# A change to a kernel

A Trainium2 kernel in raw Bass. Each change is traced through the code before it is run; then its result is given, and at the end why.

## The inputs

From the reference program:

~~~python
kernel_name = 'mk_conv_attn_hybrid_d2_conv_nchw128_r2_8d187c'
~~~

The reference program's inputs, by name, type and shape:

~~~text
x: float32 [4, 64, 32, 32]
L0_conv_gamma: float32 [64]
L0_conv_beta: float32 [64]
L0_conv_W_in: float32 [256, 64]
L0_conv_conv_w: float32 [128, 1, 4]
L0_conv_conv_b: float32 [128]
L0_conv_W_x: float32 [36, 128]
L0_conv_W_dt: float32 [128, 4]
L0_conv_b_dt: float32 [128]
L0_conv_A_log: float32 [128, 16]
L0_conv_D_skip: float32 [128]
L0_conv_W_out: float32 [64, 128]
L0_conv_W_p: float32 [64, 64]
L0_conv_b_p: float32 [64]
L0_conv_s1: float32 [1]
L0_conv_s2: float32 [1]
L1_attn_Wq: float32 [64, 64]
L1_attn_Wk: float32 [64, 64]
L1_attn_Wv: float32 [64, 64]
L1_ffn_ffn_w1: float32 [33, 19, 64, 256]
L1_ffn_ffn_b1: float32 [33, 19, 256]
L1_ffn_ffn_w2: float32 [33, 19, 256, 64]
L1_ffn_ffn_b2: float32 [33, 19, 64]
L1_ffn_wq: float32 [33, 19, 64, 64]
L1_ffn_wk: float32 [33, 19, 64, 64]
L1_ffn_wv: float32 [33, 19, 64, 64]
L1_ffn_wo: float32 [33, 19, 64, 64]
L1_ffn_attn_mask: bool [33, 19]
L1_ffn_ffn_mask: bool [33, 19]
~~~

## The kernel

This version passes the check below. Parts that the changes do not touch are left out, as marked.

~~~python
import concourse.bass as bass
from concourse import mybir
from contextlib import ExitStack
FP32 = mybir.dt.float32
BF16 = mybir.dt.bfloat16
I32 = mybir.dt.int32
U32 = mybir.dt.uint32
U8 = mybir.dt.uint8
ALU = mybir.AluOpType
ACT = mybir.ActivationFunctionType
AX = mybir.AxisListType
B, C, L = 4, 64, 1024
DI, NS, DR = 128, 16, 4
NSEQ = 2 * B
NSTEP, NOPS, HID = 33, 19, 256
XW = L + 4
HALF = 512
# ... lines 18 to 20 left out
SCALE = float(C) ** -0.5
IDN, PAIR, CEN, MEAN, CAUS, SELV, IOTA, PERM = 0, 128, 256, 384, 512, 640, 672, 744
CONSTW = PERM + C
MASKW = -(-NSTEP * NOPS // 4)
def atleast(eng, sem, value):
    if not isinstance(value, int) or value > 0:
        eng.wait_ge(sem, value)
# ... lines 28 to 30 left out
class Attention:
    GRP = T2C // 128
    def __init__(self, nc, ctx, w, causal, bufs=None):
        tag = "l1_" if causal else "ex_"
        def sb(name, shape):
            return ctx.enter_context(nc.sbuf_tensor(tag + name, shape, FP32))
        def ps(name, shape):
            return ctx.enter_context(nc.psum_tensor(tag + name, shape, FP32))
        def sem(name):
            return ctx.enter_context(nc.semaphore(tag + name))
# ... lines 41 to 54 left out
        self.turned, self.pts_dve, self.pts_act = sem("turned"), sem("pts_dve"), sem("pts_act")
# ... lines 56 to 58 left out
        for sem, count in counts:
            eng.sem_inc(sem, count)
    def prime_pe(self, pe):
        for sem, count in ((self.q_full, 4), (self.k_full, 4), (self.v_full, 4), (self.s_full, 2 * self.GRP),
                           (self.turned, 4 * self.GRP), (self.o_full, self.GRP)):
            pe.sem_inc(sem, count)
    def prime_act(self, act):
        for sem, count in ((self.q_out, 4), (self.v_act, 2), (self.p_done, 2 * self.GRP), (self.pts_act, 2 * self.GRP), (self.rb_out, self.GRP)):
            act.sem_inc(sem, count)
    def prime_dve(self, dve):
        for sem, count in ((self.k_out, 4), (self.v_dve, 2), (self.nm_done, 2 * self.GRP), (self.pts_dve, 2 * self.GRP),
                           (self.rc_done, self.GRP), (self.o_out, self.GRP)):
# ... lines 71 to 88 left out
        return sum(len(self.halves(v)) for v in range(g)) if self.causal else 2 * g
# ... lines 90 to 103 left out
    def pe_project_v(self, pe, k, src, wv, quads):
        nc = self.nc
        for m in quads:
            atleast(pe, (self.v_dve, self.v_act)[m % 2], 2 * k + m // 2)
            for j in range(4):
                g = 4 * m + j
                last = nc.tensor.matmul((self.ob, self.rb)[m % 2][:, j * 128:(j + 1) * 128],
                                        src[:, g * 128:(g + 1) * 128], wv[:, :], start=True, stop=True)
            last.then_inc(self.v_full, 1)
    def act_project(self, act, k, chunks):
        for c in chunks:
            act.wait_ge(self.q_full, 4 * k + c + 1)
            self.nc.scalar.activation(self.qt[:, c * HALF:(c + 1) * HALF], self.pt[:, 0:HALF], ACT.Copy,
                                      scale=SCALE).then_inc(self.q_out, 1)
# ... lines 118 to 132 left out
    def pe_scores(self, pe, k, g):
# ... lines 134 to 138 left out
        for a in range(0, plain, HALF):
            m = min(HALF, plain - a)
            for r in range(2):
                rows = slice(C * r, C * r + C)
                last = nc.tensor.matmul(self.s[r][:, o + a:o + a + m], self.qt[rows, g * 128:(g + 1) * 128],
# ... lines 144 to 146 left out
        if self.causal:
            for r in range(2):
                rows = slice(C * r, C * r + C)
# ... lines 150 to 154 left out
    def pe_turn(self, pe, k, g, r):
        nc = self.nc
        pe.wait_ge(self.p_done, 2 * (self.GRP * k + g) + r + 1)
        if g == 0 and r == 0 and not self.causal:
            pe.wait_ge(self.q_out, 4 * k + 4)
            pe.wait_ge(self.k_out, 4 * k + 4)
        for h, (a, m) in enumerate(self.halves(g)):
            if r == 0 and not (self.small(g) and self.small(g - 1)):
                atleast(pe, self.pts_act, self.evacs_done(k, g))
            if r == 0 and self.small(g - 1):
                atleast(pe, self.pts_dve, self.evacs_done(k, g))
            if r == 1 and self.small(g):
                atleast(pe, self.pts_act, self.evacs_done(k, g))
            if r == 1 and not self.small(g):
                pe.wait_ge(self.pts_dve, self.evacs_done(k, g) + len(self.halves(g)))
            o = self.turn_start(g, r)
            for j in range(a, a + m, 128):
                last = nc.tensor.transpose(self.pt[:, o + j:o + j + 128], self.p[g % 2][r][:, j:j + 128],
                                           self.w["cst"][:, IDN:IDN + 128])
            last.then_inc(self.turned, 1)
    def pe_values(self, pe, k, g, early=None):
        nc, p, bank = self.nc, g // 8, (self.ob, self.rb)[g % 2]
# ... lines 177 to 191 left out
        for j in range(n):
            for r in range(2):
                last = nc.tensor.matmul(bank[C * r:C * r + C, 0:128], self.vv[:, p * 8 + j, r, :],
# ... lines 195 to 225 left out
    def dve_turned(self, dve, k, g):
        for h, (a, m) in enumerate(self.halves(g)):
            dve.wait_ge(self.turned, self.turns_done(k, g, 0) + h + 1)
            atleast(dve, self.o_full, self.GRP * k + g - 1)
            self.nc.vector.tensor_copy(self.pts[g % 2][0][:, a:a + m], self.pt[:, a:a + m]).then_inc(self.pts_dve, 1)
# ... lines 231 to 270 left out
        bank = (self.ob, self.rb)[g % 2]
# ... lines 272 to 297 left out
def build_all(nc, w, inp, scr, out):
    ctx = ExitStack()
    with ctx:
        def sb(name, shape, dt=FP32):
            return ctx.enter_context(nc.sbuf_tensor(name, shape, dt))
        def ps(name, shape):
# ... lines 304 to 313 stand in the diff
        gate = [gate_all[:, i * L:(i + 1) * L] for i in range(2)]
        dt_all = sb("dt_all", [DI, 2 * L])
        dt = [dt_all[:, i * L:(i + 1) * L] for i in range(2)]
        dtu_all = sb("dtu_all", [DI, 2 * L])
        dtu = [dtu_all[:, i * L:(i + 1) * L] for i in range(2)]
        yg = [sb(f"yg_{i}", [DI, L]) for i in range(2)]
        bcs = [sb(f"bcs_{i}", [128, HALF]) for i in range(2)]
# ... lines 321 to 331 stand in the diff
        b_full, dbu_done, da_done, scan_done = sem("b_full"), sem("dbu_done"), sem("da_done"), sem("scan_done")
        pooled_done, hc_done, hc_used = sem("pooled_done"), sem("hc_done"), sem("hc_used")
        y_free, xm_done = sem("y_free"), sem("xm_done")
        px_full = [sem(f"px_full{h}") for h in range(2)]
        px_free = [sem(f"px_free{h}") for h in range(2)]
        u_done, bc_done = sem("u_done"), sem("bc_done")
# ... lines 338 to 343 stand in the diff
        ident, xs = w["cst"][:, IDN:IDN + 128], w["xs"]
        def half(h):
# ... lines 346 to 357 stand in the diff
        def full(s, piece):
            if s == 0:
                return {X: 1, DT: 2, ADD: 3}[piece]
            return 3 + 5 * (s - 1) + outs_before(s - 1) + piece
        def bc_at(s, h):
            return px[h][:, :] if s else pb[1][:, h * HALF:(h + 1) * HALF]
# ... lines 364 to 367 left out
        def freed(s):
            return 1 + 2 * (s - 1) + outs_before(s - 1) if s else 0
        def freed_out(b):
            return freed(2 * b + 3) + 2 if b < B - 1 else freed(NSEQ)
        cst = w["cst"]
        nat = gate[1][:, :].rearrange("p (s c) -> p s c", c=128)
        NCA, NCB, NBC, NO, NP_, NQ, NK, NV = range(8)
# ... lines 375 to 383 left out
        stats, mv = sb("stats", [128, 2, 2, 6]), sb("mv", [128, 2, 2])
        gm, gdev, grs = sb("gm", [128, 2]), sb("gdev", [128, 2]), sb("grs", [128, 2])
        z0, zn = [dbu[p] for p in range(2)], [hh[p] for p in range(2)]
        sq, sd = [dt[1], u2[1]], [dtu[1], yg[1]]
        aff = [[hc[0], hc[1]], [dt[1], dtu[1]]]
# ... lines 389 to 399 stand in the diff
            sem("gsd_done"), sem("grs_done"), sem("z0_done"), sem("dev_done"), sem("sq_done"), sem("var_done"))
        sd_done, rs_done, zn_done, lo_set, hi_set, aff_done = (
            sem("sd_done"), sem("rs_done"), sem("zn_done"), sem("lo_set"), sem("hi_set"), sem("aff_done"))
        xs_in = [sem(f"xs_in{s}") for s in range(NSEQ)]
# ... lines 404 to 414 left out
        at = Attention(nc, ctx, w, True, bufs)
# ... lines 416 to 450 left out
        wa = [store[:, 128 * i:128 * i + 128] for i in range(4)]
        w1, w2 = store[:, 512:512 + HID], store[:, 768:896].rearrange("p (m c) -> p m c", m=2)
        b1, b2 = store[:, 896:898], store[:, 898:899]
        row, top, idx = store[0:1, 900:932], store[0:1, 932:940], store[0:1, 940:948].bitcast(U32)
        nxt, nxt_i, word = store[0:1, 948:949], store[0:1, 949:950].bitcast(I32), store[0:1, 952:956].bitcast(I32)
        zh = [[[t[:, m * HALF:(m + 1) * HALF] for m in range(2)] for t in pair] for pair in ((hc[1], hc[2]), (cc[2], cc[3]))]
        token = da[2][:, 0:130]
# ... lines 458 to 461 left out
        zeroed, att_loaded, hid_loaded, ffn_loaded = sem("ex_zeroed"), sem("att_loaded"), sem("hid_loaded"), sem("ffn_loaded")
        row_full, pick, word_done, word_read = sem("row_full"), sem("pick"), sem("word_done"), sem("word_read")
        wo_full, h_att, z1_full, zh_act, zh_dve, z2_full, h_ffn = (
# ... lines 465 to 471 stand in the diff
        def run(eng, attend, feed, select=None):
            word_regs = [eng.alloc_register(f"word{i}") for i in range(4)]
# ... lines 474 to 508 left out
        def pe_x(pe, s, h):
            atleast(pe, px_free[h], freed(s))
            if s == 0:
# ... lines 512 to 519 stand in the diff
        def pe_bc(pe, s, h):
            pe.wait_ge(u_done, 2 * s + h + 1)
            if s:
                pe.wait_ge(g_done, 2 * (s - 1) + h + 1)
            else:
                pe.wait_ge(turn_out, len(turns))
            nc.tensor.matmul(bc_at(s, h), w["wbc"][:, :], u2[s % 2][:, half(h)], start=True, stop=True,
                             skip_group_check=True).then_inc(px_full[h] if s else bc0_full[h], 1)
        def pe_dt(pe, s, h):
# ... lines 529 to 534 stand in the diff
            pe.wait_ge(ln_done, 2 * s + h + 1)
            nc.tensor.matmul(px[h][:, :], ident, ex[:, half(h)], start=False, stop=False, skip_group_check=True)
            nc.tensor.matmul(px[h][:, :], ident, rl[:, half(h)], start=False, stop=True,
                             skip_group_check=True).then_inc(px_full[h], 1)
        def pe_gate(pe, q, h):
            if q < LAST:
# ... lines 541 to 553 stand in the diff
                pe.wait_ge(bc_done, 2 * q + 2)
            atleast(pe, scan_done, u - 1)
            for h in range(2):
                last = nc.tensor.matmul(pb[u % 2][:, half(h)], cst[part(h), SELV + n:SELV + n + 1].broadcast_to((C, 128)),
                                        bcs[q % 2][part(h), :], start=True, stop=True)
            last.then_inc(b_full, 1)
        def pe_sum(pe, u):
# ... lines 561 to 567 stand in the diff
                for t in range(2):
                    last = nc.tensor.matmul(py[part(t), half(r)], ident[part(r), part(r)], hc[u % NHC][part(r), half(t)],
                                            start=(n == 0), stop=(n == NS - 1), skip_group_check=True)
                last.then_inc(hc_used, 1)
        def pe_skip(pe, q):
            for r in range(2):
                for t in range(2):
                    nc.tensor.matmul(py[part(t), half(r)], w["dskd"][part(r), part(r)], u2[q % 2][part(r), half(t)],
                                     start=False, stop=False, skip_group_check=True)
# ... lines 577 to 582 stand in the diff
                for h in range(2):
                    at, rows = (s * B + b) * XW + 3 + h * HALF + h, slice(C * h, C * h + C)
                    to = part(b % 2)
                    nc.tensor.matmul(px[h][to, :], w["skip"][rows, s, to], xs[rows, at:at + HALF], start=(s == 0), stop=False, skip_group_check=True)
        def pe_out_late(pe, b):
            to = part(b % 2)
            for r in range(2):
                pe.wait_ge(y_free, 2 * (2 * b + 1) + r + 1)
                for s in range(2):
                    for t in range(2):
                        last = nc.tensor.matmul(px[t][to, :], w["wo"][part(t), part(r)], yg[s][part(t), half(r)],
                                                start=False, stop=(r == 1 and s == 1), skip_group_check=True)
                        if r == 1 and s == 1:
                            last.then_inc(px_full[t], 1)
# ... lines 597 to 603 left out
        WDT = len(early)
# ... lines 605 to 609 left out
        def pe_turn(pe, n):
            if n == 0:
                pe.wait_ge(scaled, 4)
            if n == 2:
                pe.wait_ge(vec_in, 16 * 6)
            if n == 3:
                pe.wait_ge(act_w_in, 16 * 8)
            if n == WDT + 1:
                pe.wait_ge(mixed_done, 7)
            atleast(pe, turn_out, n - 1)
            if n == WDT:
                pe.wait_ge(turn_out, 4)
                nc.tensor.matmul(turn_at(n), nat_x, wdtT, start=True, stop=True).then_inc(turned, 1)
                return
            src, rows, to, _ = turns[n]
            if n == len(turns) - 1:
                pe.wait_ge(s_spread, 2)
            nc.tensor.transpose(turn_at(n, to.shape), src, cst[0:rows, IDN:IDN + rows]).then_inc(turned, 1)
# ... lines 628 to 630 left out
        def pe_dev(pe, p, h):
            pe.wait_ge(z0_done, 2 * p + h + 1)
            nc.tensor.matmul(dev_at[p][h], cst[:, CEN:CEN + 128], z0[p][:, half(h)], start=True, stop=True).then_inc(dev_done, 1)
# ... lines 634 to 675 left out
        def pe_v(pe, m):
            pe.wait_ge(zq_done, 2 * (m // 2) + 2)
            for j in range(4):
                g = 4 * m + j
                last = nc.tensor.matmul(v_at[m][:, j * 128:(j + 1) * 128], zq[:, g * 128:(g + 1) * 128], w["wv1"][:, :],
# ... lines 681 to 745 left out
        def pe_hidden(pe, k, ka, c):
            pe.wait_ge(h_ffn, NCH * (k - 1) + NCH)
            pe.wait_ge(h_att, NCH * (ka - 1) + c + 1)
            for m, used in ((0, zh_act), (1, zh_dve)):
                for r in range(2):
                    pe.wait_ge(used, 2 * (NCH * k + c) + r - 1)
                    rows = slice(C * r, C * r + C)
# ... lines 753 to 756 left out
        def pe_feed(pe, k, ka, e, n, b):
            pe.wait_ge(hid_loaded, HID_LOADS * k + HID_LOADS)
            pe_hidden(pe, k, ka, 0)
            for c in range(NCH):
# ... lines 761 to 770 left out
                for m, made in ((0, zh_act), (1, zh_dve)):
                    pe.wait_ge(made, 2 * (NCH * k + c) + 2)
                    for r in range(2):
                        last = nc.tensor.matmul(py[C * r:C * r + C, col(c % 2)], w2[:, m, :], zh[c % 2][r][m],
                                                start=(m == 0), stop=(m == 1), skip_group_check=True)
                last.then_inc(z2_full, 1)
# ... lines 777 to 780 left out
        def _(pe):
            ea.prime_pe(pe)
# ... lines 783 to 795 stand in the diff
                pe_turn(pe, n)
            for h in range(2):
                pe_x(pe, 0, h)
            for n in range(WDT + 5, len(turns)):
                pe_turn(pe, n)
# ... lines 801 to 803 left out
                pe_bc(pe, 0, h)
            pe_late(pe)
# ... lines 806 to 811 stand in the diff
            pe.wait_ge(sd_done, 4)
            pe_b(pe, 0)
            for u in range(UNITS):
# ... lines 815 to 842 stand in the diff
            pe_sum(pe, UNITS - 2)
            pe_scores(pe, 0)
            pe_sum(pe, UNITS - 1)
            pe_out_late(pe, B - 1)
            at.pe_turn(pe, 0, 0, 0)
# ... lines 848 to 947 left out
        def act_gate(act, q, h):
            act.wait_ge(px_full[h], full_gate(q))
            atleast(act, y_free, 2 * (q - 2) + h + 1)
            nc.scalar.activation(gate[q % 2][:, half(h)], px[h][:, :], ACT.Silu).then_inc(g_done, 1)
        def act_exp(act, u):
# ... lines 953 to 957 left out
            if pooled(u):
                if u == 1:
                    act.wait_ge(bc_done, 2)
# ... lines 961 to 972 stand in the diff
            nc.scalar.activation(w["xm2"][r:r + C, at:at + HALF], px[h][r:r + C, :], ACT.Copy).then_inc(xm_done, 1)
            act.wait_ge(xm_done, 2 * b + h + 1)
            act.sem_inc(px_free[h], 1)
# ... lines 976 to 981 left out
        def act_mid_exp(act, call, c):
            act.wait_ge(ln_sd, nth(call, c) + 1)
            nc.scalar.activation(sd_at(c), sd_at(c), ACT.Exp, scale=-0.5).then_inc(ln_rs, 1)
# ... lines 985 to 1056 left out
        def _(act):
# ... lines 1058 to 1106 left out
            for piece in (act_dt, act_one, act_bc, act_ln):
                for h in range(2):
# ... lines 1109 to 1114 stand in the diff
            for h in range(2):
                act_dt_out(act, 0, h)
            act.wait_ge(small_done, 1)
# ... lines 1118 to 1144 stand in the diff
                act_q(act, c)
            for r in range(2):
                at.act_exp(act, 0, 0, r)
            for h in range(2):
                act_out(act, B - 1, h)
# ... lines 1150 to 1206 left out
        def dve_dtu(dve, s, h):
            dve.wait_ge(dt_done, 2 * s + h + 1)
            if s >= 2:
                dve.wait_ge(pooled_done, NP * (s - 1))
            if s == 1:
                for v in (5, 7):
                    dve.wait_ge(xs_in[v], 32)
            nc.vector.tensor_tensor(dtu[s % 2][:, half(h)], px[h][:, :], u2[s % 2][:, half(h)], ALU.mult).then_inc(dtu_done, 1)
            dve.wait_ge(dtu_done, 2 * s + h + 1)
            dve.sem_inc(px_free[h], 1)
        def dve_unit(dve, u):
            q, n = divmod(u, NS)
            if n == 0:
                dve.wait_ge(dtu_done, 2 * q + 2)
            if pooled(u):
# ... lines 1222 to 1234 stand in the diff
            for h in range(2):
                dve.wait_ge(hc_used, 2 * NS * (q + 1) - 1 + h)
# ... lines 1237 to 1239 left out
                nc.vector.tensor_tensor(yg[q % 2][:, half(h)], py[:, half(h)], gate[q % 2][:, half(h)], ALU.mult).then_inc(y_free, 1)
        def dve_turned(dve, n):
            to, by = (w["wdt"][:, :], 1.0) if n == WDT else turns[n][2:]
            dve.wait_ge(turned, n + 1)
            nc.vector.tensor_scalar(to, turn_at(n, to.shape), by, None, ALU.mult).then_inc(turn_out, 1)
# ... lines 1245 to 1250 left out
        def dve_group(dve, p):
            here = slice(p, p + 1)
            dve.wait_ge(pair_done, p + 1)
            nc.vector.tensor_tensor(gdev[:, here], mv[:, p, 0:1], pg[p][:, 0:1], ALU.subtract).then_inc(gn_chain, 1)
            nc.vector.tensor_copy(gm[:, here], pg[p][:, 0:1]).then_inc(gn_chain, 1)
            dve.wait_ge(gn_chain, 3 * p + 1)
            nc.vector.scalar_tensor_tensor(gdev[:, here], gdev[:, here], gdev[:, here], pg[p][:, 1:2], ALU.mult, ALU.add).then_inc(gn_chain, 1)
        def dve_normed(dve, p, h):
            dve.wait_ge(grs_done, p + 1)
            dve.wait_ge(gn_chain, 3 * p + 3)
            at = p * L + h * HALF
            nc.vector.tensor_scalar(z0[p][:, half(h)], w["xst"][:, at:at + HALF], gm[:, p:p + 1], grs[:, p:p + 1],
                                    ALU.subtract, ALU.mult).then_inc(z0_done, 1)
# ... lines 1264 to 1302 left out
        def finish(dve, g):
            here, temp = slice(g * 128, g * 128 + 128), o[:, (g % 8) * 128:(g % 8) * 128 + 128]
# ... lines 1305 to 1311 stand in the diff
                dve.wait_ge(row_full, 1)
                nc.vector.tensor_copy(row[:, 0:NOPS], px[0][0:1, 256:256 + NOPS]).then_inc(pick, 1)
            at.output(dve, 0, g, temp)
            dve.wait_ge(at.o_out, g + 1)
            nc.vector.tensor_tensor(t2[:, here], temp, t1[:, here], ALU.add).then_inc(t2_done, 1)
        def dve_h(dve, c):
            dve.wait_ge(ln_rs, LN3 + c + 1)
            nc.vector.tensor_tensor(hn[:, col(c)], last_dev[c], last_sd(c), ALU.mult).then_inc(h_att, 1)
# ... lines 1320 to 1383 left out
        @block.vector
        def _(dve):
# ... lines 1386 to 1403 stand in the diff
                dve_zn(dve, 0, h)
                dve_lowered(dve, h)
            for n in range(WDT + 1, WDT + 5):
                dve_turned(dve, n)
            for n in range(WDT + 5, len(turns)):
# ... lines 1409 to 1413 left out
            nc.vector.tensor_tensor(w["bp"][:, :], w["vcol"][:, 0, 5:6], pb[0][:, 128:129], ALU.add).then_inc(wp_out, 1)
            dve.wait_ge(a_exp, 1)
            nc.vector.tensor_scalar(w["aneg"][:, :], w["aneg"][:, :], -1.0, None, ALU.mult).then_inc(small_done, 1)
# ... lines 1417 to 1422 left out
            for u in range(UNITS):
                q, n = divmod(u, NS)
                if n == LAG and q > 0:
                    dve_y(dve, q - 1)
# ... lines 1427 to 1435 stand in the diff
            for c in range(2):
                dve_k(dve, c)
# ... lines 1438 to 1477 left out
                dve_h(dve, c)
            finish(dve, GRP - 1)
# ... lines 1480 to 1493 stand in the diff
            k, q = pool_count(u), u // NS
            pool.wait_ge(bb_in[k % 2], 16 * (k // 2 + 1))
            pool.wait_ge(dtu_done, 2 * q + 2)
            if k >= NDB:
                v = next(v for v in range(u - 1, -1, -1) if pooled(v) and pool_count(v) == k - NDB)
                pool.wait_ge(scan_done, v + 1)
            nc.gpsimd.tensor_tensor(dbu[k % NDB][:, :], bb[k % 2][:, :], dtu[q % 2][:, :], ALU.mult).then_inc(pooled_done, 1)
# ... lines 1501 to 1515 left out
        def pool_codes(pool):
# ... lines 1517 to 1524 left out
            nc.gpsimd.tensor_scalar(flags[:, 1, :], flags[:, 1, :], 2.0, None, ALU.mult).then_inc(code_chain, 1)
# ... lines 1526 to 1528 left out
            nc.gpsimd.tensor_scalar(flags[:, 1, :], flags[:, 0, :], 0.0, 1000.0, ALU.is_equal, ALU.mult).then_inc(code_chain, 1)
# ... lines 1530 to 1532 left out
            nc.gpsimd.tensor_tensor(w["code"][:, 0:n].rearrange("a (b o) -> a b o", o=NOPS),
                                    flags[:, 0, :].rearrange("a (b o) -> a b o", o=NOPS),
                                    cst[0:1, IOTA:IOTA + NSTEP].unsqueeze(2).broadcast_to((1, NSTEP, NOPS)), ALU.add).then_inc(code_chain, 1)
        @block.gpsimd
# ... lines 1537 to 1544 stand in the diff
                s = slice(C * r, C * r + C)
                for slot, name in ((NP_, "W_p"), (NQ, "Wq"), (NK, "Wk"), (NV, "Wv")):
                    pool.dma_start(nat[s, slot, s], inp[name]).then_inc(late_in, 16)
            nc.gpsimd.memset(svec, 1.0).then_inc(s_spread, 1)
            nc.gpsimd.memset(xs[:, :].rearrange("p (s t) -> p s t", t=XW)[:, :, 0:4], 0.0).then_inc(pad_set, 1)
# ... lines 1550 to 1552 left out
            for slot, lo, hi in ((0, 3, 2), (1, 1, 0)):
                for part, tap in ((0, lo), (1, hi)):
                    nc.gpsimd.tensor_scalar(nat2[:, slot, C * part:C * part + C].rearrange("p (y x) -> p y x", y=8), shuffled(win[:, 0, :]),
                                            conv_w[:, tap:tap + 1], None, ALU.mult).then_inc(mixed_done, 1)
# ... lines 1557 to 1573 left out
            pool.wait_ge(turn_out, len(turns))
            for k in range(2):
                rows = slice(C * k, C * k + C)
                for i, at in ((0, IDN + C * k), (1, PERM)):
                    for r in range(2):
                        nc.gpsimd.tensor_scalar(w["skip"][rows, i, C * r:C * r + C], cst[rows, at:at + C],
                                                w["scol"][rows, i:i + 1], None, ALU.mult).then_inc(skip_set, 1)
                pool.wait_ge(skip_set, 4 * k + 4)
            nc.gpsimd.tensor_scalar(w["dskd"][:, :], cst[:, IDN:IDN + 128], w["dsk"][:, :], None, ALU.mult).then_inc(sel_done, 1)
            affine(1, 0)
# ... lines 1584 to 1596 stand in the diff
                pool_sum(pool, c)
                if c < NCH - 1:
# ... lines 1599 to 1622 left out
        def sp_scratch(sp, s):
            sp.wait_ge(bc_done, 2 * s + 2)
            if s >= 2:
                for i in range(NCC):
                    sp.wait_ge(c_in[i], 16 * len([u for u in range(NS * (s - 1)) if u % NCC == i]))
                for i in range(2 if NP else 0):
                    sp.wait_ge(bb_in[i], 16 * ((NP * (s - 1) + 1 - i) // 2))
            for h in range(2):
                sp.dma_start(scr[s % 2, :, half(h)], bcs[s % 2][C * h:C * h + 32, :]).then_inc(scr_in, 16)
        def sp_c(sp, u):
# ... lines 1633 to 1639 stand in the diff
                return
            k, (q, n) = pool_count(u), divmod(u, NS)
            if n < 3:
                sp.wait_ge(scr_in, 32 * (q + 1))
            atleast(sp, pooled_done, k - 1)
            sp.dma_start(bb[k % 2][:, :], scr[q % 2, n:n + 1, :].broadcast_to((128, L))).then_inc(bb_in[k % 2], 16)
        @block.sync
        def _(sp):
            xd = inp["x"].rearrange("(p r) c h w -> p (r c) (h w)", r=2)
            for p in range(2):
                sp.dma_start(w["xst"][:, p * L:(p + 1) * L], xd[p, :, :]).then_inc(x_in[p], 16)
# ... lines 1651 to 1659 left out
            def spread(s):
                b, kind = s // 2, s % 2
                p, rows = b // 2, slice(C * (b % 2), C * (b % 2) + C)
# ... lines 1663 to 1705 left out
        at = 0
# ... lines 1707 to 1727 left out
    same = (r[:, None] // C == r[None, :] // C)
# ... lines 1729 to 1753 left out
~~~

## The check

Each version is built for the chip and then run in the instruction-level simulator with its race detector on. The run must end, and the outputs must be finite and agree with the reference within bounds. A version can fail by a data race, a semaphore race, a deadlock, NaN or inf, wrong values, a read of memory that it has not written, or a refusal by the build. The simulator fills memory that was never written with NaN and refuses most reads of bytes that still belong to an earlier tile.

## Change 1, to the kernel above

~~~diff
--- before.py
+++ after.py
@@ -304,10 +304,10 @@
             return ctx.enter_context(nc.psum_tensor(name, shape, FP32))
         def sem(name):
             return ctx.enter_context(nc.semaphore(name))
-        POOLED = (1, 4, 6, 8, 10, 12, 14)
-        NP = len(POOLED)
-        NHH, NHC, NCC, NDA, NDB, LAG = 4, 3, 4, 3, 2, 3
-        LAST, UNITS, SKIP_AT, AHEAD = NSEQ - 1, NS * NSEQ, 8, 1
+        POOLED, CROSSED = ((1, 3, 6, 8, 11, 13), (1, 3, 5, 8, 10, 13)), ((5, 10, 15), (6, 11, 15))
+        NP = len(POOLED[0])
+        NHH, NHC, NCC, NDA, NDB, LAG = 4, 4, 4, 3, 2, 4
+        LAST, UNITS, SKIP_AT = NSEQ - 1, NS * NSEQ, 8
         u2_all = sb("u2_all", [DI, 2 * L])
         u2 = [u2_all[:, i * L:(i + 1) * L] for i in range(2)]
         gate_all = sb("gate_all", [DI, 2 * L])
@@ -321,11 +321,13 @@
         da = [sb(f"da_{i}", [DI, L]) for i in range(NDA)]
         hh_all = sb("hh_all", [DI, NHH * L])
         hh = [hh_all[:, i * L:(i + 1) * L] for i in range(NHH)]
-        hc = [sb(f"hc_{i}", [DI, L]) for i in range(NHC)]
-        cc = [sb(f"cc_{i}", [DI, L]) for i in range(NCC)]
+        hc_all, cc_all = sb("hc_all", [DI, NHC * L]), sb("cc_all", [DI, NCC * L])
+        hc = [hc_all[:, i * L:(i + 1) * L] for i in range(NHC)]
+        cc = [cc_all[:, i * L:(i + 1) * L] for i in range(NCC)]
         bb = [sb(f"bb_{i}", [DI, L]) for i in range(2 if NP else 0)]
         dbu = [sb(f"dbu_{i}", [DI, L]) for i in range(NDB if NP else 0)]
         ex, rl = sb("ex", [DI, L]), sb("rl", [DI, L])
+        dtu_t, cross, b_t = sb("dtu_t", [128, L]), sb("cross", [128, L]), sb("b_t", [128, 2, L // 128, NS])
         pb = [ps(f"pb_{i}", [DI, L]) for i in range(2)]
         px = [ps(f"px_{h}", [128, HALF]) for h in range(2)]
         py = ps("py", [DI, L])
@@ -338,6 +340,8 @@
         g_done, d_read, e_done, one_done, lost_done, ln_done, dt_done, dtu_done = (
             sem("g_done"), sem("d_read"), sem("e_done"), sem("one_done"), sem("lost_done"),
             sem("ln_done"), sem("dt_done"), sem("dtu_done"))
+        dtu_turned, dtu_t_done, b_turned, b_t_done = sem("dtu_turned"), sem("dtu_t_done"), sem("b_turned"), sem("b_t_done")
+        cross_done, cross_full = sem("cross_done"), sem("cross_full")
         scr_in = sem("scr_in")
         c_in = [sem(f"c_in{i}") for i in range(NCC)]
         bb_in = [sem(f"bb_in{i}") for i in range(2)]
@@ -346,12 +350,28 @@
             return slice(h * HALF, (h + 1) * HALF)
         def part(r):
             return slice(C * r, C * r + C)
+        def shifted(q):
+            return 1 if q == 0 or (q % 2 and q < LAST) else 0
         def pooled(u):
-            return u % NS in POOLED
+            return u % NS in POOLED[shifted(u // NS)]
         def pool_count(u):
-            return NP * (u // NS) + sum(1 for n in POOLED if n < u % NS)
+            return NP * (u // NS) + sum(1 for n in POOLED[shifted(u // NS)] if n < u % NS)
+        def crossed(u):
+            return u % NS in CROSSED[shifted(u // NS)]
+        def cross_count(u):
+            return len(CROSSED[0]) * (u // NS) + sum(1 for n in CROSSED[shifted(u // NS)] if n < u % NS)
+        def cross_step(u):
+            return u - (3 if u % NS == NS - 1 and shifted(u // NS) else 2)
+        def da_count(u):
+            return u - pool_count(u)
         def own_count(u):
-            return u - pool_count(u)
+            return da_count(u) - cross_count(u)
+        def block_at(j):
+            return slice(128 * j, 128 * j + 128)
+        def hc_count(u):
+            if u < 2:
+                return u + 1
+            return 2 + u // 2 if u < UNITS - 2 else u + 3 - UNITS // 2
         def outs_before(q):
             return max(0, (q - 1) // 2)
         X, GATE, BC, DT, ADD = range(1, 6)
@@ -389,11 +409,11 @@
         dev_at = [[t[:, h * HALF:(h + 1) * HALF] for h in range(2)] for t in (pb[0], py)]
         var_at = [[px[h][:, :] for h in range(2)], [pb[0][:, h * HALF:(h + 1) * HALF] for h in range(2)]]
         pg = [dev_at[p][0][:, 0:2] for p in range(2)]
-        ones_set, pad_set, nat_set = sem("ones_set"), sem("pad_set"), sem("nat_set")
+        ones_set, pad_set = sem("ones_set"), sem("pad_set")
         cst_in, win_in, vec_in, act_w_in, late_in, s_in = (
             sem("cst_in"), sem("win_in"), sem("vec_in"), sem("act_w_in"), sem("late_in"), sem("s_in"))
         x_in = [sem(f"x_in{p}") for p in range(2)]
-        scaled, turned, turn_out, s_spread, vec_used = sem("scaled"), sem("turned"), sem("turn_out"), sem("s_spread"), sem("vec_used")
+        scaled, turned, turn_out, s_spread = sem("scaled"), sem("turned"), sem("turn_out"), sem("s_spread")
         a_exp, stats_done, aggr_done, pair_done, gn_chain = (
             sem("a_exp"), sem("stats_done"), sem("aggr_done"), sem("pair_done"), sem("gn_chain"))
         gsd_done, grs_done, z0_done, dev_done, sq_done, var_done = (
@@ -465,7 +485,7 @@
             sem("wo_full"), sem("h_att"), sem("z1_full"), sem("zh_act"), sem("zh_dve"), sem("z2_full"), sem("h_ffn"))
         fin_done, fin_last, first_stored, stored, passed = (
             sem("fin_done"), sem("fin_last"), sem("first_stored"), sem("stored"), sem("passed"))
-        token_done, token_set = sem("token_done"), sem("token_set")
+        token_done = sem("token_done")
         ATT_LOADS, HID_LOADS, FFN_LOADS = 8 * 16, 3 * 16, 3 * 16
         RUNS = (4, 3, 3)
         PICK = 9
@@ -512,8 +532,10 @@
                 pe.wait_ge(lo_set, h + 1)
                 pe.wait_ge(hi_set, h + 1)
                 pe.wait_ge(rs_done, h + 1)
-            elif h == 0:
-                pe.wait_ge(xs_in[s], 32)
+            else:
+                if h == 0:
+                    pe.wait_ge(xs_in[s], 32)
+                pe.wait_ge(dtu_t_done, 2 * (s - 1) + h + 1)
             at = xs_at(s) + h * HALF
             nc.tensor.matmul(px[h][:, :], w["wca"][:, s % 2, :], xs[:, at + 3:at + 3 + HALF], start=True, stop=False)
             nc.tensor.matmul(px[h][:, :], w["wcb"][:, s % 2, :], xs[:, at + 1:at + 1 + HALF], start=False, stop=True).then_inc(px_full[h], 1)
@@ -529,6 +551,8 @@
             pe.wait_ge(u_done, 2 * s + h + 1)
             if s:
                 pe.wait_ge(px_free[h], freed(s) + 1)
+                if h == 1:
+                    pe.wait_ge(b_t_done, s + 1)
             nc.tensor.matmul(px[h][:, :], w["wdt"][:, :], u2[s % 2][:, half(h)], start=True, stop=False,
                              skip_group_check=True).then_inc(px_full[h], 1)
         def pe_dt_add(pe, s, h):
@@ -541,13 +565,40 @@
                 pe.wait_ge(u_done, 2 * (q + 1) + h + 1)
             else:
                 pe.wait_ge(px_free[h], freed(NSEQ))
+                pe.wait_ge(dtu_t_done, 2 * q + h + 1)
             rows = part(h)
             for t in range(2):
                 at = xs_at(q) + t * HALF + 3 + h
                 last = nc.tensor.matmul(px[h][part(t), :], w["wg"][rows, q % 2, rows], xs[rows, at:at + HALF], start=True, stop=True)
             last.then_inc(px_full[h], 1)
+        def b_turned_at(s):
+            return (px[1] if s else pb[1])[:, 0:256].rearrange("p (j r) -> p j r", r=32)
+        def pe_b_t(pe, s):
+            if s:
+                pe.wait_ge(px_free[1], freed(s) + 1)
+            else:
+                pe.wait_ge(bc_done, 2)
+            for j in range(8):
+                rows = slice(C * (j // 4), C * (j // 4) + 32)
+                last = nc.tensor.transpose(b_turned_at(s)[:, j, :], bcs[s % 2][rows, block_at(j % 4)], cst[rows, IDN + rows.start:IDN + rows.stop])
+            last.then_inc(b_turned, 1)
+        def pe_dtu_t(pe, s):
+            for h in range(2):
+                pe.wait_ge(px_free[h], freed(s) + 2 if s else 1)
+                for j in range(4):
+                    last = nc.tensor.transpose(px[h][:, block_at(j)], dtu[s % 2][:, block_at(4 * h + j)], ident)
+                last.then_inc(dtu_turned, 1)
+        def pe_cross(pe, u):
+            atleast(pe, scan_done, u - 1)
+            pe.wait_ge(cross_done, cross_count(u) + 1)
+            for j in range(8):
+                last = nc.tensor.transpose(pb[u % 2][:, block_at(j)], cross[:, block_at(j)], ident)
+            last.then_inc(cross_full, 1)
         def pe_b(pe, u):
             if u >= UNITS or pooled(u):
+                return
+            if crossed(u):
+                pe_cross(pe, u)
                 return
             q, n = divmod(u, NS)
             if n == 0:
@@ -561,7 +612,7 @@
             if u < 0:
                 return
             q, n = divmod(u, NS)
-            pe.wait_ge(hc_done, u + 1)
+            pe.wait_ge(hc_done, hc_count(u))
             for r in range(2):
                 if n == 0:
                     atleast(pe, y_free, 2 * (q - 1) + r + 1)
@@ -577,6 +628,8 @@
         def pe_out_early(pe, b):
             for h in range(2):
                 pe.wait_ge(px_free[h], freed_out(b))
+                if b < B - 1:
+                    pe.wait_ge(dtu_t_done, 2 * (2 * b + 3) + h + 1)
                 if b == B - 1:
                     pe.wait_ge(g_done, 2 * LAST + h + 1)
             for s in range(2):
@@ -783,13 +836,15 @@
             ea.prime(pe, (wo_full, NCH), (z1_full, 4 * NCH), (z2_full, NCH))
             pe.wait_ge(cst_in, 16)
             pe_pair(pe, 0)
-            for n in range(WDT + 1):
+            for h in range(2):
+                pe_dev(pe, 0, h)
+            for n in range(2):
                 pe_turn(pe, n)
-            for h in range(2):
-                pe_dev(pe, 0, h)
             pe_pair(pe, 1)
             for h in range(2):
                 pe_var(pe, 0, h)
+            for n in range(2, WDT + 1):
+                pe_turn(pe, n)
             for h in range(2):
                 pe_dev(pe, 1, h)
             for n in range(WDT + 1, WDT + 5):
@@ -806,6 +861,7 @@
             pe_wp(pe)
             for h in range(2):
                 pe_var(pe, 1, h)
+            pe_b_t(pe, 0)
             for h in range(2):
                 pe_dt_add(pe, 0, h)
             pe.wait_ge(sel_done, 1)
@@ -815,28 +871,34 @@
                 q, n = divmod(u, NS)
                 pe_b(pe, u + 1)
                 pe_sum(pe, u - LAG)
+                o = shifted(q)
+                if u == 0:
+                    pe_dtu_t(pe, 0)
                 for h in range(2):
                     if q < LAST:
-                        if n == 0:
+                        if n == o:
                             pe_x(pe, q + 1, h)
-                        if n == 3:
+                        if n == 3 + o:
                             pe_bc(pe, q + 1, h)
-                        if n == 5:
+                        if n == 5 + o and h == 0:
+                            pe_b_t(pe, q + 1)
+                        if n == 5 + h + o:
                             pe_dt(pe, q + 1, h)
-                        if n == 8 + h:
+                        if n == 10 + h + o:
                             pe_dt_add(pe, q + 1, h)
-                    if n == 1:
+                        if n == 13 + o and h == 0:
+                            pe_dtu_t(pe, q + 1)
+                    if n == 1 + o:
                         pe_gate(pe, q, h)
-                    if q % 2 == 0 and q > 0:
-                        if n == 13 and h == 0:
-                            pe_out_early(pe, q // 2 - 1)
-                        if n == 14 and h == 0:
-                            pe_out_late(pe, q // 2 - 1)
+                    if q % 2 == 0 and q > 0 and n == 15 and h == 0:
+                        pe_out_early(pe, q // 2 - 1)
+                        pe_out_late(pe, q // 2 - 1)
                     if n == 5 and h == 0:
                         pe_skip(pe, q)
                 if q == LAST:
                     pe_first_pair(pe, n)
             pe_qk(pe, 0)
+            pe_sum(pe, UNITS - 4)
             pe_first_pair(pe, NS)
             pe_sum(pe, UNITS - 3)
             pe_qk(pe, 1)
@@ -961,12 +1023,27 @@
                 atleast(act, scan_done, u - 1)
                 to = pb[u % 2]
             else:
-                k = own_count(u)
+                k = da_count(u)
                 if k >= NDA:
-                    behind = next(v for v in range(u - NDA, -1, -1) if not pooled(v) and own_count(v) == k - NDA)
+                    behind = next(v for v in range(u - NDA, -1, -1) if not pooled(v) and da_count(v) == k - NDA)
                     act.wait_ge(scan_done, behind + 1)
                 to = da[k % NDA]
             nc.scalar.activation(to[:, :], dt[q % 2][:, :], ACT.Exp, scale=w["aneg"][:, n:n + 1]).then_inc(da_done, 1)
+        def act_dtu_t(act, s):
+            for h in range(2):
+                act.wait_ge(dtu_turned, 2 * s + h + 1)
+                nc.scalar.activation(dtu_t[:, half(h)], px[h][:, :], ACT.Copy).then_inc(dtu_t_done, 1)
+        def act_b_t(act, s):
+            act.wait_ge(b_turned, s + 1)
+            nc.scalar.activation(b_t[:, s % 2, :, :], b_turned_at(s)[:, :, 0:NS], ACT.Copy).then_inc(b_t_done, 1)
+        def act_cross(act, u):
+            q, n = divmod(u, NS)
+            act.wait_ge(b_t_done, q + 1)
+            act.wait_ge(dtu_t_done, 2 * q + 2)
+            atleast(act, cross_full, cross_count(u))
+            for j in range(8):
+                last = nc.scalar.activation(cross[:, block_at(j)], dtu_t[:, block_at(j)], ACT.Copy, scale=b_t[:, q % 2, j, n:n + 1])
+            last.then_inc(cross_done, 1)
         def act_out(act, b, h):
             act.wait_ge(px_full[h], full_out(b))
             r, at = C * (b % 2), (b // 2) * L + h * HALF
@@ -1109,6 +1186,7 @@
                     piece(act, 0, h)
             for h in range(2):
                 log(1, h)
+            act_b_t(act, 0)
             act.preload_act_table_set("exp_and_others")
             for h in range(2):
                 inverse(1, h)
@@ -1118,27 +1196,37 @@
             act_exp(act, 0)
             for u in range(UNITS):
                 q, n = divmod(u, NS)
-                if u == 0 or n != AHEAD + 1:
+                o = shifted(q)
+                if n != 2 + o:
                     act_exp(act, u + 1)
-                if n == AHEAD:
+                if n == 1 + o:
                     act_exp(act, u + 2)
+                if u == 0:
+                    act_dtu_t(act, 0)
                 for h in range(2):
+                    if q % 2 and q > 1 and n == 0:
+                        act_out(act, q // 2 - 1, h)
                     if q < LAST:
-                        if n == 1:
+                        if n == 1 + o:
                             act_x(act, q + 1, h)
-                        if n == 4:
+                        if n == 4 + o:
                             act_bc(act, q + 1, h)
-                        if n == 6 + h:
+                        if n == 6 + o and h == 0:
+                            act_b_t(act, q + 1)
+                        if n == 6 + h + o:
                             act_dt(act, q + 1, h)
                             act_one(act, q + 1, h)
-                        if n == 8:
+                        if n == 9 + o:
                             act_ln(act, q + 1, h)
-                        if n == 9 + h:
+                        if n == 11 + h + o:
                             act_dt_out(act, q + 1, h)
-                    if n == 2:
+                        if n == 14 + o and h == 0:
+                            act_dtu_t(act, q + 1)
+                    if n == 2 + o:
                         act_gate(act, q, h)
-                    if q % 2 == 0 and q > 0 and n == 15:
-                        act_out(act, q // 2 - 1, h)
+                for v in range(u + 2, u + 4):
+                    if v < UNITS and crossed(v) and cross_step(v) == u:
+                        act_cross(act, v)
                 if q == LAST:
                     act_first_pair(act, n)
             for c in range(2):
@@ -1222,13 +1310,16 @@
                 dve.wait_ge(pooled_done, pool_count(u) + 1)
                 decay, drive = pb[u % 2], dbu[pool_count(u) % NDB]
             else:
-                k = own_count(u)
-                dve.wait_ge(b_full, k + 1)
-                nc.vector.tensor_tensor(pb[u % 2][:, :], pb[u % 2][:, :], dtu[q % 2][:, :], ALU.mult).then_inc(dbu_done, 1)
-                dve.wait_ge(dbu_done, k + 1)
-                decay, drive = da[k % NDA], pb[u % 2]
+                if crossed(u):
+                    dve.wait_ge(cross_full, cross_count(u) + 1)
+                else:
+                    k = own_count(u)
+                    dve.wait_ge(b_full, k + 1)
+                    nc.vector.tensor_tensor(pb[u % 2][:, :], pb[u % 2][:, :], dtu[q % 2][:, :], ALU.mult).then_inc(dbu_done, 1)
+                    dve.wait_ge(dbu_done, k + 1)
+                decay, drive = da[da_count(u) % NDA], pb[u % 2]
             dve.wait_ge(da_done, u + 1)
-            atleast(dve, hc_done, u - NHH + 1)
+            atleast(dve, hc_done, hc_count(u - NHH))
             nc.vector.tensor_tensor_scan(hh[u % NHH][:, :], decay[:, :], drive[:, :], 0.0,
                                          ALU.mult, ALU.add).then_inc(scan_done, 1)
         def dve_y(dve, q):
@@ -1305,7 +1396,7 @@
             if g == 6:
                 dve.wait_ge(at.rb_out, g + 1)
                 dve.wait_ge(token_done, 3)
-                dve.wait_ge(token_set, 1)
+                dve.wait_ge(zeroed, len(wa) + 1)
                 nc.vector.tensor_tensor(token[:, 0:1], px[0][:, 256:257], token[:, 129:130], ALU.mult).then_inc(token_done, 1)
             if g == 8:
                 dve.wait_ge(at.rb_out, g + 1)
@@ -1386,18 +1477,20 @@
             ea.prime_dve(dve)
             ea.prime(dve, (h_ffn, NCH), (zh_dve, 2 * NCH))
             dve_stats(dve, 0)
+            dve_group(dve, 0)
+            for h in range(2):
+                dve_normed(dve, 0, h)
             dve.wait_ge(win_in, 16 * 3)
             for slot, lo, hi in ((NCA, 3, 2), (NCB, 1, 0)):
                 for part, tap in ((0, lo), (1, hi)):
                     nc.vector.tensor_scalar(nat[:, slot, C * part:C * part + C], win[:, 0, :],
                                             conv_w[:, tap:tap + 1], None, ALU.mult).then_inc(scaled, 1)
-            dve_group(dve, 0)
             dve_stats(dve, 1)
-            for h in range(2):
-                dve_normed(dve, 0, h)
-            for n in range(WDT + 1):
+            for n in range(2):
                 dve_turned(dve, n)
             dve_group(dve, 1)
+            for n in range(2, WDT + 1):
+                dve_turned(dve, n)
             for h in range(2):
                 dve_normed(dve, 1, h)
             for h in range(2):
@@ -1427,9 +1520,9 @@
                 dve_unit(dve, u)
                 for h in range(2):
                     if q < LAST:
-                        if n == 7 + h:
+                        if n == 7 + h + shifted(q):
                             dve_lost(dve, q + 1, h)
-                        if n == 9 + h:
+                        if n == 11 + h + shifted(q):
                             dve_dtu(dve, q + 1, h)
                 if q == LAST:
                     dve_first_pair(dve, n)
@@ -1480,14 +1573,16 @@
             for c in (2, 3):
                 dve_h(dve, c)
             run(dve, dve_attend, dve_feed, dve_select)
-        def pool_hc(pool, u):
-            pool.wait_ge(scan_done, u + 1)
-            pool.wait_ge(c_in[u % NCC], 16 * (u // NCC + 1))
+        def pool_hc(pool, u, count):
+            pool.wait_ge(scan_done, u + count)
+            for v in range(u, u + count):
+                pool.wait_ge(c_in[v % NCC], 16 * (v // NCC + 1))
             if u < 2:
                 for v in ((2,), (1, 3))[u]:
                     pool.wait_ge(xs_in[v], 32)
-            atleast(pool, hc_used, 2 * (u - NHC + 1))
-            nc.gpsimd.tensor_tensor(hc[u % NHC][:, :], hh[u % NHH][:, :], cc[u % NCC][:, :], ALU.mult).then_inc(hc_done, 1)
+            atleast(pool, hc_used, 2 * (u + count - NHC))
+            here = slice(u % NHC * L, (u % NHC + count) * L)
+            nc.gpsimd.tensor_tensor(hc_all[:, here], hh_all[:, here], cc_all[:, here], ALU.mult).then_inc(hc_done, 1)
         def pool_drive(pool, u):
             if u >= UNITS or not pooled(u):
                 return
@@ -1537,8 +1632,8 @@
         def _(pool):
             nc.gpsimd.memset(w["eps"][:, :], EPS).then_inc(ones_set, 1)
             nc.gpsimd.memset(w["mone"][:, :], -1.0).then_inc(ones_set, 1)
-            nc.gpsimd.memset(nat[:, NP_:NV + 1, :], 0.0).then_inc(nat_set, 1)
-            pool.wait_ge(nat_set, 1)
+            nc.gpsimd.memset(nat[:, NP_:NV + 1, :], 0.0).then_inc(ones_set, 1)
+            pool.wait_ge(ones_set, 3)
             for i, name in ((0, "s1"), (1, "s2")):
                 pool.dma_start(sval[i:i + 1, :], inp[name].rearrange("(a c) -> a c", a=1)).then_inc(s_in, 16)
             for r in range(2):
@@ -1584,13 +1679,19 @@
             affine(1, 1)
             for u in range(2):
                 pool_drive(pool, u)
-            for u in range(UNITS):
-                pool_drive(pool, u + 2)
-                pool_hc(pool, u)
+            for u in range(0, UNITS, 2):
+                if u in (0, UNITS - 2):
+                    for v in (u, u + 1):
+                        pool_drive(pool, v + 2)
+                        pool_hc(pool, v, 1)
+                else:
+                    for v in (u, u + 1):
+                        pool_drive(pool, v + 2)
+                    pool_hc(pool, u, 2)
             pool.wait_ge(hc_used, 2 * UNITS)
             for t in wa:
                 nc.gpsimd.memset(t, 0.0).then_inc(zeroed, 1)
-            nc.gpsimd.memset(token[:, 0:128], 0.0).then_inc(token_set, 1)
+            nc.gpsimd.memset(token[:, 0:128], 0.0).then_inc(zeroed, 1)
             pool_codes(pool)
             for c in range(NCH):
                 pool.wait_ge(h_att, c + 1)
@@ -1633,7 +1734,7 @@
             q, n = divmod(u, NS)
             if n == 0:
                 sp.wait_ge(scr_in, 32 * (q + 1))
-            atleast(sp, hc_done, u - NCC + 1)
+            atleast(sp, hc_done, hc_count(u - NCC))
             sp.dma_start(cc[u % NCC][:, :], scr[q % 2, NS + n:NS + n + 1, :].broadcast_to((128, L))).then_inc(c_in[u % NCC], 16)
         def sp_b(sp, u):
             if u >= UNITS or not pooled(u):
~~~

### Trace

1. Hunks in order.
- Constants: two `POOLED` sets, new `CROSSED`, NP 6, NHC 4, LAG 4.
- `hc`, `cc` become slices of `hc_all`, `cc_all`; new SBUF `dtu_t`, `cross`, `b_t`; six semaphores added, three removed.
- Helpers `shifted`, `crossed`, `cross_step`, `da_count`, `hc_count`.
- `pe_x`, `pe_dt`, `pe_gate`, `pe_out_early` gain waits on `dtu_t_done` or `b_t_done`.
- New `pe_b_t` (writes `px[1]`/`pb[1]` columns 0:256), `pe_dtu_t` (`px[h]`), `pe_cross` (`pb[u % 2]`).
- PE prologue reordered; loop steps moved by `o`.
- ScalarE: `act_dtu_t`, `act_b_t`, `act_cross`; `act_out` moved.
- VectorE: crossed branch, token wait, prologue order.
- Pool: paired `pool_hc`, merged memset semaphores. SP: `hc_count` wait.

2. Space. SBUF grows per partition by 4096 (fourth `hc`) + 4096 + 4096 + 1024 (`b_t`, 2·8·16·4) = 13312 bytes. The total cannot be formed, since allocations are left out. No PSUM tensor is added. The semaphore count rises by three.

3. Counts. `shifted` is 1 for q = 0, 1, 3, 5 and 0 for q = 2, 4, 6, 7. Both sets are disjoint from their crossed sets. `hc_done` increments: u=0 gives 1, u=1 gives 2, pair (2,3) gives 3, pair (124,125) gives 64, then 65 and 66. `hc_count`: 2+1=3, 2+62=64, 126+3−64=65, 66. For negative u the value is at most 0 and `atleast` skips. The paired slices are [0:2L] or [2L:4L], with NHH = NHC = NCC = 4. The reuse wait `2 * (u + count - NHC)` at u=4 is 4, the sums of units 0 and 1, whose slots are overwritten.

4. Does pairing deadlock? Pair (u, u+1) needs `pe_sum(u-3)`, issued at PE trip u+1 after `pe_b(u+2)`, which waits `scan_done >= u+1` unless u+2 is pooled. Scan u needs the pair holding u−4, which is earlier. The drives for u+2 and u+3 precede the pair and wait on a scan two pooled units back, at most u. Pool never waits on its own later work here.

5. `dtu_t` reuse. `act_dtu_t(q+1)` at n=14+o overwrites `dtu_t`; crosses of sequence q must come first. Shifted: v=15 is issued at step 12, the overwrite at 15. Unshifted: step 13, overwrite at 14. First crosses of q+1 come at step 3 or 4. ScalarE's queue is strict FIFO by the Trainium skill's "PSUM — Partial Sum Buffer", so the reads are issued before the write; `dtu_turned` additionally follows `dve_dtu`. For `cross`, `atleast(act, cross_full, cross_count(u))` holds the rewrite until the previous transposes complete.

6. `pe_dtu_t`. For s=0 it waits `px_free[h] >= 1`, raised by `dve_dtu(0,h)` after `dtu_done`. For s=1 it waits `freed(1)+2 = 3`: increments are 1 (dtu 0), 2 (a free after B/C; line left out), 3 (`dve_dtu(1)`). `freed(2) = 3` agrees. The next writers of `px[h]` wait `dtu_t_done`: `pe_x(s)` on 2(s−1)+h+1, `pe_out_early(b)` on 2(2b+3)+h+1, the last gate on 2·7+h+1. `pe_x` after an out waits `freed(s)`, including `act_out`, now at n=0 of the odd q, ahead of PE's n=1. These orders hold.

7. `pe_cross`. `atleast(pe, scan_done, u - 1)` means scan u−2, the last reader of `pb[u % 2]`, is done. Layout: `dtu_t` block j holds time 128j.. on partitions, scale is `b_t[:, q % 2, j, n]`, and the back transpose gives dtu·B. Block j of `b_turned_at` takes half j//4, columns 128(j%4), so times agree. The fp32 transposes write 4-byte PSUM words; operands are legal.

8. Does `pe_b_t` collide with itself? The loop is `for j in range(8)` with `rows = slice(C * (j // 4), C * (j // 4) + 32)`. j = 0..3 read operands at partitions 0:32, j = 4..7 at 64:96. The Trainium skill's "TensorE: Matmul & The Clock Gate" says the row of the tile position comes from the operands' start partition, so these are row tiles 0 and 64. The output `b_turned_at(s)[:, j, :]` is columns 32j:32j+32 of all 128 partitions; columns 0:256 are 1024 bytes in one bank (`px[1]`, or the first bank of `pb[1]`). Only `last` carries an increment, and no PE wait stands between j=3 and j=4. The PSUM page states that different row tiles cannot access one bank at once, that software must synchronise them, and that two such writes of one tiling mode into one bank and quadrant raise the collision at four or more fp32 columns; these write 32. Matmuls complete in order, but row tiles overlap in flight, so order does not separate them.

9. Layout elsewhere in the printed code. `pe_b` sends `part(h)` to `half(h)`, `pe_sum` sends `part(r)` to `half(r)`, `pe_out_late` sends `part(t)` to `px[t]`, `pe_scores` uses `self.s[r]`. Each row tile gets its own bank. `pe_b_t` is the only printed block that puts two row tiles in one bank. It first runs as `pe_b_t(pe, 0)` in the prologue, and again for s = 1..7.

10. Readers around `pe_b_t`. For s=0 it waits `bc_done >= 2`, covering the reads of `pb[1]`; `pe_var(1,h)` writes `pb[0]`, another tensor. The next writer of `pb[1]` is `act_exp(1)` on ScalarE, issued after `act_b_t(0)`. For s≥1, `px_free[1] >= freed(s)+1` is taken to follow `act_bc`, whose lines are left out. `pe_dt(s,1)` waits `b_t_done >= s+1`; `pe_dt(s,0)` writes `px[0]`. `act_b_t` reads columns 0:16 of each 32, all written.

11. Prologue order. PE: pair 0, dev 0, turns 0–1, pair 1, var 0, turns 2..WDT, dev 1. VectorE supplies `z0_done`, then `scaled`, then stats 1, matching these waits. `pe_dev(0,0)` overwrites `pg[0]` after `z0_done`, which follows `gn_chain >= 3`. `turn_at` is left out, so its banks against `pb[0]` and `px` in the new order cannot be traced.

12. Merged semaphores. Pool waits `ones_set >= 3`, all three memsets. Other waiters on `ones_set` and `zeroed` are left out; a wait on `ones_set >= 2` or `zeroed >= 4` now has a further increment that could stand in for an earlier one if Pool completions are unordered. `zeroed >= len(wa)+1 = 5` counts all five. This remains a possible semaphore race only.

13. Weighing. The row-tile writes of step 8 are unordered on every schedule and occur in the prologue, before the unit loop. The semaphore merges of step 12 and the bank use of step 11 depend on unseen lines and rank lower, as does an SBUF overflow at build. The forecast is a PSUM bank conflict between the j=3 and j=4 transposes of `pe_b_t(pe, 0)` in `pb[1]`, reported as a data race.

Verdict before the run: it fails with a data race (chance of passing: 17 in 100).

### Result

The version failed with a data race.

~~~text
PsumBankConflict: PSUM bank conflict (core 0): PE WRITE(pb_1) and the earlier PE WRITE(pb_1) both use PSUM bank 2, partitions 0-31, and nothing orders them: the earlier instruction is PE instruction #41 and engine PE is only synchronized with PE instructions through #35. PSUM collision: two Tensor Engine matmuls from different row tiles (stationary operands at SBUF partitions 0 and 64, tiling mode 32x128) write the same PSUM bank quadrant (partitions 0-127 and 0-127) without ordering. The PE array runs different row tiles of one tiling mode concurrently; on trn2 this is NRT error 1004 (PSUM_COLLISION) at 4 or more fp32 columns per matmul and silently wrong sums at 1-2 columns.
Prior Instruction I-150 :  PE Matmult out=[dt.float32@pb_1_set+96:[[1024, 128], [1, 32]]] in=[dt.float32@w_cst_set:[[808, 32], [1, 32]], dt.float32@bcs_0_set+384:[[512, 32], [1, 128]]] start_tensor_calc=True stop_tensor_calc=True is_transpose=True tile_size=(32, 128) tile_position=(0, 0) 
Current Instruction I-151 :  PE Matmult out=[dt.float32@pb_1_set+128:[[1024, 128], [1, 32]]] in=[dt.float32@w_cst_set+51776:[[808, 32], [1, 32]], dt.float32@bcs_0_set+32768:[[512, 32], [1, 128]]] start_tensor_calc=True stop_tensor_calc=True is_transpose=True tile_size=(32, 128) tile_position=(64, 0) 
~~~

## Trying a fix

Step 8 found it: I-150 is j=3 (column 96, position (0, 0)), I-151 is j=4 (column 128, position (64, 0)), both in `pb_1`. A completion wait between row groups is needed; `px[1]` offers later calls one bank only.

~~~diff
--- before.py
+++ after.py
@@ -582,4 +582,7 @@
                 rows = slice(C * (j // 4), C * (j // 4) + 32)
                 last = nc.tensor.transpose(b_turned_at(s)[:, j, :], bcs[s % 2][rows, block_at(j % 4)], cst[rows, IDN + rows.start:IDN + rows.stop])
+                if j == 3:
+                    last.then_inc(b_turned, 1)
+                    pe.wait_ge(b_turned, 2 * s + 1)
             last.then_inc(b_turned, 1)
         def pe_dtu_t(pe, s):
@@ -1035,5 +1038,5 @@
                 nc.scalar.activation(dtu_t[:, half(h)], px[h][:, :], ACT.Copy).then_inc(dtu_t_done, 1)
         def act_b_t(act, s):
-            act.wait_ge(b_turned, s + 1)
+            act.wait_ge(b_turned, 2 * s + 2)
             nc.scalar.activation(b_t[:, s % 2, :, :], b_turned_at(s)[:, :, 0:NS], ACT.Copy).then_inc(b_t_done, 1)
         def act_cross(act, u):
~~~

The wait makes j=3 complete before j=4 starts, in every sequence. `b_turned` now rises twice per call: PE waits for 2s+1, ScalarE for 2s+2. The next call's increment follows `b_t_done`, so neither wait can be overtaken. No space or semaphore is added, and PE waits only on work already issued. The remaining risk is a fault hidden later, such as the merged `ones_set` or `zeroed` counts; it weighs less than the cure. Chance of passing: 80 in 100.

The patched version failed with a data race.

~~~text
RaceCondition: Single-core race (core 0)
WRITE(dtu_t) without proper synchronization with prior op READ(dtu_t) which is Activation instruction #220, but this WRITE is only synchronized with Activation instructions through #216.
Prior Instruction I-4197 : ACT Activation wait:S[cross_full]>=8 out=[dt.float32@cross_set:[[1024, 128], [1, 128]]] in=[dt.float32@dtu_t_set:[[1024, 128], [1, 128]], 0, dt.float32@b_t_set+15:[[256, 128], [1, 1]], 0] func=ActivationFunctionType.Copy 
Current Instruction I-4208 : ACT Activation wait:S[dtu_turned]>=7 out=[dt.float32@dtu_t_set:[[1024, 128], [1, 512]]] in=[dt.float32@px_0_set:[[512, 128], [1, 512]], 0, 1, 0] func=ActivationFunctionType.Copy  update:S[dtu_t_done]++1
~~~

### A second try, on top of the first

The `b_turned` fault is gone; another that it hid now shows. I-4208 waits `dtu_turned` 7 = 2·3+0+1, so it is `act_dtu_t(act, 3)`, h=0. I-4197 waits `cross_full` 8 = 3·2+2 and reads `b_t` column 15: the cross of u=47. It is issued at n=13 of q=2, the overwrite at n=14, and `dtu_turned` does not follow it. ScalarE is synchronized through #216 only, the read is #220: step 5 took issue order for completion. The change's `act_dtu_t` needs the completion of all crosses of earlier sequences, 3s of them, counted by `cross_done`. Waiting there covers both halves. `cross` is already guarded by `cross_full`; `b_t` gets its guard from the same wait, one sequence earlier.

~~~diff
--- before.py
+++ after.py
@@ -1034,4 +1034,5 @@
             nc.scalar.activation(to[:, :], dt[q % 2][:, :], ACT.Exp, scale=w["aneg"][:, n:n + 1]).then_inc(da_done, 1)
         def act_dtu_t(act, s):
+            atleast(act, cross_done, len(CROSSED[0]) * s)
             for h in range(2):
                 act.wait_ge(dtu_turned, 2 * s + h + 1)
~~~

Each rewrite of `dtu_t` now follows the completion of the 3s crosses that read it. All are issued earlier on ScalarE, the last of each sequence at step 12 or 13 against 15 or 14, and their `cross_full` waits concern transposes already due, so no deadlock arises. The next `cross_done` increment comes after this wait. For s=0 the wait is skipped. What remains is code after q=2: the moved `act_out`, the last pairs and the merged `zeroed` count. Chance of passing: 80 in 100.

The patched version passed the check.

Both patches cure what they name: the run with the first patch no longer reports the row tiles, and the second passes the check, though the patched version was not run on a chip. The patch gives up overlap of the two halves of `pe_b_t`, and lets ScalarE hold `act_dtu_t` until earlier crosses finish. Crossing, pairing and the merged semaphores stay. The second message is the race detector's finding; the runs do not show that a chip would let the later ScalarE write pass the earlier ScalarE read.

## Why change 1 failed

The first fault falls under the rule in the Trainium skill's "PSUM — Partial Sum Buffer": row tiles of one tiling mode run concurrently, and two of them writing one bank quadrant without ordering raise error 1004 at four or more fp32 columns. These write 32, so a chip would be harmed too. Older row-tiled loops such as `pe_b` and `pe_sum` were protected by `half(h)` and `half(r)`, which give each row tile its own bank.

The second fault has another rule: in this check a buffer read by a compute instruction may be rewritten by a later instruction only after a wait, direct or through another engine's waits, or an explicit drain has shown its last read complete, even when reader and writer are on one engine. For such a reader and writer the race detector does not take issue order for completion. In a shifted sequence `pe_dtu_t` stands at n=14, after `pe_b(pe, u + 1)` has run `pe_cross` for step 15 and waited for `cross_done`, so `dtu_turned` does follow the reads. In an unshifted sequence it stands at n=13, one trip before that `pe_cross`, and nothing makes the rewrite wait for the cross of step 15.

The trace in hindsight. Step 8 decided the first fault, and step 13 named the pair that the message reports. Step 5 closed the reuse of `dtu_t` on issue order alone ("the reads are issued before the write"), which the second run showed to be too little for the check. Steps 2, 6, 10, 11 and 12 rested on left-out lines. The patched version keeps the same allocations, prologue order and merged `ones_set` and `zeroed` counts, so the build has space and the simulator found no race there.

To carry over. When a loop of matmuls or transposes changes the start partition of its operands from trip to trip, work out the PSUM bank and quadrant of each output: different row tiles of one tiling mode need different banks or quadrants, or a wait for completion or an explicit drain between them, and a full-height operand avoids separate row tiles. Disjoint columns of one bank do not separate them. When a buffer is reused on one engine, look for a wait on the completion of its last readers, direct or through another engine, or an explicit drain, on every schedule of the loop; issue order of compute instructions is not enough for the check.
